# A change to a kernel

A Trainium2 kernel in Tile for eight cores. Each change is traced through the code before it is run; then its result is given, and at the end why.

## The inputs

From the reference program:

~~~python
kernel_name = 'mk_conv_seq_d2_conv_nchw192_914bc8'
~~~

The reference program's inputs, by name, type and shape, before any split over the cores:

~~~text
x: bfloat16 [8, 192, 64, 64]
L0_conv_ln_w: bfloat16 [192]
L0_conv_ln_b: bfloat16 [192]
L0_conv_in_proj_w: bfloat16 [384, 192]
L0_conv_conv_w: bfloat16 [192, 1, 3, 3]
L0_conv_conv_b: bfloat16 [192]
L0_conv_x_proj_w: bfloat16 [4, 20, 192]
L0_conv_dt_proj_w: bfloat16 [4, 192, 12]
L0_conv_dt_proj_b: bfloat16 [4, 192]
L0_conv_A_log: bfloat16 [4, 192, 4]
L0_conv_Ds: bfloat16 [4, 192]
L0_conv_out_norm_w: bfloat16 [192]
L0_conv_out_norm_b: bfloat16 [192]
L0_conv_out_proj_w: bfloat16 [192, 192]
L1_conv_g_w: bfloat16 [96, 192]
L1_conv_g_b: bfloat16 [96]
L1_conv_theta_w: bfloat16 [96, 192]
L1_conv_theta_b: bfloat16 [96]
L1_conv_phi_w: bfloat16 [96, 192]
L1_conv_phi_b: bfloat16 [96]
L1_conv_W_w: bfloat16 [192, 96]
L1_conv_W_b: bfloat16 [192]
~~~

## The kernel

This version passes the check below. Parts that the changes do not touch are left out, as marked.

~~~python
from contextlib import ExitStack
import ml_dtypes
import numpy as np
from concourse import mybir
from concourse.kernels.custom_comms.mesh import tile_mesh_allgather_device
BF = mybir.dt.bfloat16
F32 = mybir.dt.float32
I32 = mybir.dt.int32
AF = mybir.ActivationFunctionType
OP = mybir.AluOpType
AX = mybir.AxisListType
ET = mybir.EngineType
SLOTS = [0, 2, 1, 3]
S_MAX, S_MIN = 1e36, 1e-25
def input_shard_spec():
    return {"x": (("core_a", "core_b", "hbm"), None, None, None)}
def _consts():
    c = {}
    c["ident"] = np.eye(128)
    c["ones"] = np.ones((128, 256)) / 192.0
    rep = np.zeros((128, 4, 128))
    for s in range(4):
        for n in range(4):
            for d in range(32):
                rep[32 * s + d, s, 32 * n + d] = 1
    c["rep"] = rep.reshape(128, 512)
    ssum = np.zeros((128, 32))
    for n in range(4):
# ... lines 29 to 39 left out
    c["blk"] = blk
    ua = np.zeros((128, 4, 64))
    for j in range(4):
        for s in range(2):
            for d in range(32):
                ua[32 * j + d, j, 32 * s + d] = 1
    c["ua"] = ua.reshape(128, 256)
    ub = np.zeros((128, 2, 2, 64))
    for h in range(2):
# ... lines 49 to 54 left out
def kernel(tc, ins, outs):
# ... lines 56 to 58 left out
    W = {
# ... lines 60 to 63 left out
    mm = nc.tensor.matmul
    top = ExitStack()
    P = top.enter_context(tc.sbuf_pool(name="pers", bufs=1))
    PS = top.enter_context(tc.psum_pool(name="psb", bufs=3))
    PSY = top.enter_context(tc.psum_pool(name="psy", bufs=2))
    def big():
        return PS.tile([128, 1024], F32, name="big")
    cs_ = _consts()
    call = np.concatenate([cs_[k] for k in cs_], axis=1).astype(bf)
    ctile = P.tile([128, call.shape[1]], BF, name="consts")
    C = {}
# ... lines 75 to 79 left out
    ones = C["ones"].rearrange("p (s m) -> p s m", s=2)
    rep = C["rep"].rearrange("p (k m) -> p k m", k=4)
    selbc = C["selbc"].rearrange("p (k m) -> p k m", k=4)
    ua = C["ua"].rearrange("p (k m) -> p k m", k=4)
    ub = C["ub"].rearrange("p (h j m) -> p h j m", h=2, j=2)
    uA = P.tile([128, 4096], BF, name="uA")
    uB = P.tile([128, 2048], BF, name="uB")
    xdbl = P.tile([128, 4096], BF, name="xdbl")
    zdram = nc.dram_tensor("zscratch", [6, 128, 1024], BF)
    wx = P.tile([128, 2, 128], BF, name="wx")
    wth = P.tile([128, 2, 96], BF, name="wth")
    wph = P.tile([128, 2, 96], BF, name="wph")
    wg = P.tile([128, 2, 96], BF, name="wg")
    wwT = P.tile([128, 192], BF, name="wwT")
    wdt = P.tile([128, 6, 4, 32], BF, name="wdt")
    V1 = P.tile([128, 56], F32, name="V1")
    Aneg = P.tile([128, 24], F32, name="Aneg")
    VA = P.tile([128, 2, 8], F32, name="VA")
    VAb = P.tile([128, 2, 8], BF, name="VAb")
    V3 = P.tile([96, 2], F32, name="V3")
    V3b = P.tile([96, 2], BF, name="V3b")
    eps = P.tile([128, 1], F32, name="eps")
    rbias = P.tile([128, 2], F32, name="rbias")
    ibias = P.tile([128, 2], F32, name="ibias")
    zbias = P.tile([128, 6], F32, name="zbias")
    dsum = P.tile([128, 2], F32, name="dsum")
    wow = P.tile([128, 6, 192], BF, name="wow")
    wob = P.tile([128, 6, 192], BF, name="wob")
    dselA = P.tile([128, 128], BF, name="dselA")
    dselB = P.tile([128, 2, 64], BF, name="dselB")
    def full_mm(os_, w, cs, rAs, rB, hs=(0, 1)):
        for o, rA in zip(os_, rAs):
            mm(o, w[:, 0, cs], rA, start=True, stop=False)
        for o, h in zip(os_, hs):
            hr = slice(64 * h, 64 * h + 64)
            mm(o, w[hr, 1, cs], rB[hr, :], start=False, stop=True)
    def halves(p):
        return [p[:, 0:512], p[:, 512:1024]]
    ysball = P.tile([128, 6144], BF, name="ysball")
    ysb = [ysball[:, 1024 * j : 1024 * j + 1024] for j in range(6)]
    xhA = [ysball[:, 2048 + 1024 * i : 3072 + 1024 * i].rearrange("p (h l) -> p h l", h=2) for i in range(4)]
    xhB_ = P.tile([128, 2048], BF, name="xhB")
    xhB = [xhB_[:, 512 * i : 512 * i + 512] for i in range(4)]
    win = P.tile([128, 2, 384], BF, name="win")
    xdram = nc.dram_tensor("xscratch", [4, 8, 4096], BF)
    QB = top.enter_context(tc.sbuf_pool(name="bc", bufs=1))
    Bs = [QB.tile([128, 4096], BF, name=f"B{s}") for s in range(4)]
    Cs = [QB.tile([128, 4096], BF, name=f"C{s}") for s in range(4)]
    QD = top.enter_context(tc.sbuf_pool(name="dt", bufs=2))
    top_manual = ExitStack()
    top_manual.enter_context(tc.manual_schedule(engines={ET.PE, ET.Activation, ET.DVE, ET.Pool, ET.SP}))
    xdV = Bs[2]
    uAV = uA[:].rearrange("p (h w) -> p w h", h=64)
    uBV = uB[:].rearrange("p (h w) -> p w h", h=32)
    def order(flat, vert, s, c):
        return flat[:, 512 * c : 512 * c + 512] if s < 2 else vert[:, 8 * c : 8 * c + 8, :]
    def xd(s, c):
        return order(xdbl, xdbl[:].rearrange("p (h w) -> p w h", h=64), s, c)
    def bc_pe(s, w, c2, copy):
        p = big()
        for e in range(2):
            mm(p[:, 512 * e : 512 * e + 512], selbc[:, 2 * s + w, :], xd(s, 2 * c2 + e), start=True, stop=True)
        copy((Bs, Cs)[w][s][:, 1024 * c2 : 1024 * c2 + 1024], p[:])
    with tc.sbuf_pool(name="pre1", bufs=1) as Q1, tc.sbuf_pool(name="pre", bufs=2) as Q:
        xA, xB, warm = Bs[1], Cs[1][:, 0:2048], Cs[1][:, 2048:2560]
        diag = Cs[2][:, 0:2304].rearrange("p (a t m) -> p a t m", a=2, t=9)
        t_in = [Bs[3][:, 256 * m : 256 * m + 256] for m in range(3)]
        t_q = [Bs[3][:, 768 + 256 * m : 1024 + 256 * m] for m in range(3)]
        winr = Bs[3][:, 1536:2304].rearrange("p (s m) -> p s m", s=2)
        t_w = Bs[3][:, 2304:2496].rearrange("p (s m) -> p s m", s=2)
        t_or = Bs[3][:, 2496:2880].rearrange("p (s m) -> p s m", s=2)
        S3 = Bs[3][0:2, 2880:2976]
        wzrep = Cs[3][:, 0:1536].rearrange("p (s j q d) -> p s j q d", s=2, j=6, q=4)
        wo_t = [Cs[3][:, 1536 + 768 * a : 2304 + 768 * a].rearrange("p (j q d) -> p j q d", j=6, q=4) for a in range(2)]
        wdup = Cs[3][:, 3072:3328].rearrange("p (s m) -> p s m", s=2)
        wo_r = [t.rearrange("p (j c) -> p j c", j=6) for t in (Cs[3][:, 3328:4096], Bs[3][:, 2976:3744])]
        xAh = xA[:].rearrange("p (h l) -> p h l", h=2)
        xvh = xv[0:128, :].rearrange("p (h l) -> p h l", h=2)
        nc.vector.memset(warm, 0.0)
        nc.vector.memset(eps[:], 1e-5)
        nc.scalar.dma_start(out=ctile[:, 0:384], in_=nc.inline_tensor(call[:, 0:384].copy(), name="cst")[:, :])
        cst = nc.inline_tensor(call[:, 384:].copy(), name="cst2")
        S2 = Q1.tile([8, 256], BF, name="S2")
# ... lines 163 to 175 left out
        cw_r = Q1.tile([128, 2, 9], BF, name="cw_r")
# ... lines 177 to 179 left out
        nc.sync.dma_start(out=cw_r[64:128, 1, :], in_=cw[128:192, :])
        nc.scalar.preload_act_table_set("natural_log_exp_and_others")
        nc.sync.dma_start(out=ctile[:, 384:], in_=cst[:, :])
        t_x = Q1.tile([128, 256], BF, name="t_x")
        t_dt = Q1.tile([128, 2, 4, 32], BF, name="t_dt")
        S1 = Q1.tile([56, 128], BF, name="S1")
        AL = Q1.tile([56, 128], BF, name="AL")
        cwf = Q1.tile([128, 2, 9], F32, name="cwf")
        padA = Q1.tile([128, 66, 66], BF, name="padA")
        padB = Q1.tile([128, 34, 66], BF, name="padB")
        nc.gpsimd.memset(t_x[:], 0.0)
        nc.gpsimd.memset(t_dt[:], 0.0)
        nc.gpsimd.memset(S1[:], 0.0)
        nc.gpsimd.memset(wdt[:], 0.0)
        for t, n in ((padA, 66), (padB, 34)):
            nc.gpsimd.memset(t[:, :, 0:1], 0.0)
# ... lines 196 to 221 left out
        def tr(o, i):
            n = i.shape[0]
            nc.tensor.transpose(o, i, ident[0:n, 0:n])
        def small():
            return PSY.tile([128, 512], F32, name="sm", tag="y")
        def put(t, rows, dst, col, dup=nc.vector.tensor_copy, evac=nc.vector.tensor_copy):
            if dup:
                dup(t[0:rows, 192:256], t[0:rows, 128:192])
            pb = small()[:].bitcast(BF)
            tr(pb[:, 0:rows], t[0:rows, 0:128])
            tr(pb[:, 128 : 128 + rows], t[0:rows, 128:256])
            evac(
                dst[:, :, col : col + rows], pb[:, 0:256].rearrange("p (s m) -> p s m", s=2)[:, :, 0:rows]
            )
        allm = slice(0, 128)
        fill = []
        mub, cA, cB, sA, sB, rsd = {}, {}, {}, {}, {}, {}
        def M(i):
            p = big()
            full_mm(halves(p), ones, allm, [xAh[:, h, 512 * i : 512 * i + 512] for h in range(2)], xB[:, 512 * i : 512 * i + 512])
            mub[i] = Q.tile([128, 2, 512], BF, name="mub")
            nc.scalar.copy(mub[i][:].rearrange("p h c -> p (h c)"), p[:])
        def S(i):
            cA[i] = Q.tile([128, 2, 512], BF, name="cA", bufs=3)
            cB[i] = Q.tile([128, 512], BF, name="cB", bufs=3)
            sA[i] = Q.tile([128, 2, 512], BF, name="sA")
            sB[i] = Q.tile([128, 512], BF, name="sB")
            for h in range(2):
                hr = slice(64 * h, 64 * h + 64)
                nc.vector.tensor_tensor(cB[i][hr, :], xB[hr, 512 * i : 512 * i + 512], mub[i][hr, h, :], OP.subtract)
            nc.gpsimd.tensor_tensor(sB[i][:], cB[i][:], cB[i][:], OP.mult)
            nc.vector.tensor_tensor(cA[i][:], xAh[:, :, 512 * i : 512 * i + 512], mub[i][:], OP.subtract)
            nc.vector.tensor_tensor(sA[i][:], cA[i][:], cA[i][:], OP.mult)
        def V(i):
            p = big()
            full_mm(halves(p), ones, allm, [sA[i][:, 0, :], sA[i][:, 1, :]], sB[i])
            lv = Q.tile([128, 1024], F32, name="lv")
            rsd[i] = Q.tile([128, 2, 512], BF, name="rs")
            nc.scalar.activation(lv[:], p[:], AF.Ln, bias=eps[:])
            nc.scalar.activation(rsd[i][:].rearrange("p h c -> p (h c)"), lv[:], AF.Exp, scale=-0.5)
        def H(i):
            nc.vector.tensor_tensor(xhA[i], cA[i][:], rsd[i][:], OP.mult)
            for h in range(2):
                hr = slice(64 * h, 64 * h + 64)
                nc.vector.tensor_tensor(xhB[i][hr, :], cB[i][hr, :], rsd[i][hr, h, :], OP.mult)
        def I(i):
            pa = big()
            full_mm(halves(pa), win, slice(0, 128), [xhA[i][:, 0, :], xhA[i][:, 1, :]], xhB[i])
            nc.scalar.activation(
                padA[:, 1:65, 1:65].rearrange("p (h r) c -> p h r c", h=2)[:, :, 8 * i : 8 * i + 8, :],
                pa[:].rearrange("p (h r c) -> p h r c", h=2, r=8),
                AF.Identity,
                bias=ibias[:, 0:1],
            )
            pb = small()
# ... lines 277 to 284 left out
        def halo():
            pb = small()
            full_mm([pb[0:64, 0:64]], win, slice(128, 192), [xhA[0][:, 1, 0:64]], xhB[0][:, 0:64], (1,))
            full_mm([pb[64:128, 0:64]], win, slice(128, 192), [xhA[3][:, 0, 448:512]], xhB[3][:, 448:512], (0,))
            nc.vector.tensor_scalar(padB[0:64, 33, 1:65], pb[0:64, 0:64], ibias[0:64, 1:2], None, OP.add)
            nc.vector.tensor_scalar(padB[64:128, 0, 1:65], pb[64:128, 0:64], ibias[64:128, 1:2], None, OP.add)
        def vecs(r):
            nc.vector.tensor_copy(S2[0:r, 192:256], S2[0:r, 128:192])
            pb = small()[:].bitcast(BF)
            tr(pb[:, 0:r], S2[0:r, 0:128])
            tr(pb[:, 8 : 8 + r], S2[0:r, 128:256])
            nc.vector.tensor_copy(VAb[:, :, 0:r], pb[:, 0:16].rearrange("p (a b) -> p a b", a=2)[:, :, 0:r])
            nc.vector.tensor_copy(VA[:, :, 0:r], VAb[:, :, 0:r])
        def w_in(m, eng=nc.vector):
            if m < 2:
                put(t_in[m], 128, winr, 128 * m)
            else:
                put(t_in[m], 128, winr, 128 * m, None, nc.scalar.copy)
            ms = slice(128 * m, 128 * m + 128)
            for s in range(2):
                eng.tensor_scalar(win[:, s, ms], winr[:, s, ms], VA[:, s, 0:1], None, OP.mult)
# ... lines 306 to 318 left out
        def w_zrep():
            t = wzrep
            for s in range(2):
                nc.gpsimd.tensor_copy(
                    t[:, s], winr[:, s, 192:384].rearrange("p (j d) -> p j d", j=6).unsqueeze(2).to_broadcast([128, 6, 4, 32])
                )
        def b_z():
            t = wzrep
            p = small()
            for j in range(6):
                mm(p[:, j : j + 1], t[:, 0, j].rearrange("p q d -> p (q d)"), VAb[:, 0, 1:2], start=j == 0, stop=False, skip_group_check=True)
            for j in range(6):
                mm(p[:, j : j + 1], t[0:64, 1, j].rearrange("p q d -> p (q d)"), VAb[0:64, 1, 1:2], start=False, stop=j == 5, skip_group_check=True)
            nc.scalar.copy(zbias[:], p[:, 0:6])
        def taps(a):
            for t9 in range(9):
                nc.gpsimd.tensor_scalar(diag[:, a, t9, :], ident[:], cwf[:, a, t9 : t9 + 1], None, OP.mult)
        def w_x():
            put(t_x, 128, wx, 0, None, nc.scalar.copy)
        def w_dt():
            pb = small()[:].bitcast(BF)
            tr(pb[:, 0:128], t_dt[:, 0, :, :].rearrange("p k r -> p (k r)"))
            tr(pb[:, 128:192], t_dt[0:64, 1, :, :].rearrange("p k r -> p (k r)"))
            for s, k in enumerate(SLOTS):
                rs = slice(32 * k, 32 * k + 32)
                nc.scalar.copy(wdt[rs, :, s, :], pb[rs, 0:192].rearrange("p (j d) -> p j d", j=6))
        def w_a():
            nc.gpsimd.tensor_copy(
                S1[32:56, :].rearrange("p (n d) -> p n d", n=4), AL[32:56, :].rearrange("p (d n) -> p n d", n=4)
            )
            pb = small()[:].bitcast(BF)
            tr(pb[:, 0:56], S1[:])
            nc.scalar.copy(V1[:], pb[:, 0:56])
            nc.scalar.activation(Aneg[:], V1[:, 32:56], AF.Exp)
            nc.vector.tensor_scalar(Aneg[:], Aneg[:], -1.0, -1.0e36, OP.mult, OP.max)
        def w_vec():
            pb = small()[:].bitcast(BF)
            tr(pb[0:96, 0:2], S3)
            nc.scalar.copy(V3b[:], pb[0:96, 0:2])
            nc.gpsimd.tensor_copy(V3[:], V3b[:])
            pb = small()[:].bitcast(BF)
            tr(pb[0:96, 0:128], t_w[:, 0, :])
            tr(pb[0:96, 128:192], t_w[0:64, 1, :])
            nc.scalar.copy(wwT[0:96, :], pb[0:96, 0:192])
        def w_q(m):
            put(t_q[m], 96, (wth, wph, wg)[m], 0, None, nc.scalar.copy)
        def w_rb():
            for a in range(2):
                p = small()
                if a == 0:
                    mm(p[:, 0:1], wwT[0:96, 0:128], V3b[:, 1:2], start=True, stop=True)
                else:
                    for h in range(2):
                        mm(p[64 * h : 64 * h + 64, 0:1], wwT[0:96, 128:192], V3b[:, 1:2], start=True, stop=True)
                nc.scalar.activation(rbias[:, a : a + 1], p[:, 0:1], AF.Identity, bias=VA[:, a, 3:4])
        def w_d():
            nc.vector.reduce_sum(dsum[:], VA[:, :, 4:8], axis=AX.X)
            nc.gpsimd.tensor_scalar(dselA[:], ident[:], dsum[:, 0:1], None, OP.mult)
            nc.gpsimd.tensor_scalar(dselB[:].rearrange("p h c -> p (h c)"), ident[:], dsum[:, 1:2], None, OP.mult)
        def w_copies():
            for a, rows in ((0, 128), (1, 64)):
                nc.gpsimd.tensor_copy(
                    wo_t[a][0:rows],
                    t_or[0:rows, a, :].rearrange("c (j d) -> c j d", j=6).unsqueeze(2).to_broadcast([rows, 6, 4, 32]),
                )
        def w_out(a):
            rows = (128, 64)[a]
            pb = small()[:].bitcast(BF)
            for j in range(6):
                tr(pb[:, 128 * j : 128 * j + rows], wo_t[a][0:rows, j, :, :].rearrange("c q d -> c (q d)"))
            wo_s = wo_r[a][:, :, 0:rows]
            nc.scalar.copy(wo_s, pb[:, 0:768].rearrange("p (j c) -> p j c", j=6)[:, :, 0:rows])
            for dst, v0 in ((wow, 0), (wob, 6)):
                nc.gpsimd.tensor_tensor(
                    dst[:, :, 128 * a : 128 * a + rows],
                    wo_s,
                    V1[:, v0 : v0 + 6].unsqueeze(2).to_broadcast([128, 6, rows]),
                    OP.mult,
                )
        def conv(a, c2, es=(0, 1)):
            pad, dst = ((padA, uA), (padB, uB))[a]
            p = big()
            for e in es:
                c = 2 * c2 + e
                for t9 in range(9):
                    dy, dx = divmod(t9, 3)
                    mm(
                        p[:, 512 * e : 512 * e + 512],
                        diag[:, a, t9, :],
                        pad[:, 8 * c + dy : 8 * c + dy + 8, dx : dx + 64],
                        start=t9 == 0,
                        stop=t9 == 8,
                    )
                if fill:
                    fill.pop(0)()
            n = 512 * len(es)
            nc.scalar.activation(dst[:, 1024 * c2 : 1024 * c2 + n], p[:, 0:n], AF.Silu, bias=VA[:, a, 2:3])
        def conv_ew(eng, a, r0, nr):
            pad = (padA, padB)[a]
            acc = Q1.tile([128, nr, 64], F32, name=f"acc{a}{r0}")
            for t9 in range(9):
                dy, dx = divmod(t9, 3)
                w, v = cwf[:, a, t9 : t9 + 1], pad[:, r0 + dy : r0 + dy + nr, dx : dx + 64]
                if t9 == 0:
                    eng.tensor_scalar(acc[:], v, w, None, OP.mult)
                else:
                    eng.scalar_tensor_tensor(acc[:], v, w, acc[:], OP.mult, OP.add)
            return acc
        def silu_ew(a, r0, nr, acc):
            dst = (uA, uB)[a]
            nc.scalar.activation(
                dst[:, 64 * r0 : 64 * (r0 + nr)], acc[:].rearrange("p r c -> p (r c)"), AF.Silu, bias=VA[:, a, 2:3]
            )
        def xproj(c2):
            p = big()
            cs = [slice(512 * c, 512 * c + 512) for c in (2 * c2, 2 * c2 + 1)]
            hr = slice(64 * (c2 // 2), 64 * (c2 // 2) + 64)
            for e in range(2):
                mm(p[:, 512 * e : 512 * e + 512], wx[:, 0, :], uA[:, cs[e]], start=True, stop=False)
            for e in range(2):
                c0 = 1024 * (c2 % 2) + 512 * e
                mm(p[:, 512 * e : 512 * e + 512], wx[hr, 1, :], uB[hr, c0 : c0 + 512], start=False, stop=True)
            nc.scalar.copy(xdbl[:, 1024 * c2 : 1024 * c2 + 1024], p[:])
        def col_order(c2):
            nc.vector.tensor_copy(
                xdV[:].rearrange("p (w h) -> p h w", h=64)[:, 16 * c2 : 16 * c2 + 16, :],
                xdbl[:, 1024 * c2 : 1024 * c2 + 1024].rearrange("p (h w) -> p h w", w=64),
            )
        p = big()
        for _ in range(7):
            mm(p[:, 0:512], warm[:, 0:128], warm, start=True, stop=True)
# ... lines 450 to 466 left out
        for t, rows in ((t_x, 128), (t_in[2], 128), (t_q[0], 96), (t_q[1], 96), (t_q[2], 96)):
            nc.gpsimd.tensor_copy(t[0:rows, 192:256], t[0:rows, 128:192])
        H(1)
        V(2)
        S(3)
        taps(0)
        I(1)
        H(2)
        V(3)
        I(2)
        H(3)
        vecs(8)
        w_a()
        I(3)
        halo()
        taps(1)
        w_copies()
        w_d()
        aA = conv_ew(nc.vector, 0, 40, 8)
        aB = conv_ew(nc.vector, 1, 16, 16)
        aA2 = conv_ew(nc.vector, 0, 56, 8)
        fill += [w_x, w_dt]
        conv(0, 0)
        fill += [lambda: w_in(2, nc.gpsimd), w_vec, lambda: (w_zrep(), w_q(0)), lambda: w_q(1), lambda: w_q(2)]
        fill += [lambda: w_out(0), lambda: w_out(1), w_rb, b_z]
        conv(1, 0)
        conv(0, 1)
        silu_ew(0, 40, 8, aA)
        xproj(0)
        conv(0, 2, (0,))
        silu_ew(1, 16, 16, aB)
        xproj(1)
        for w in range(2):
            bc_pe(0, w, 0, nc.vector.tensor_copy)
        conv(0, 3, (0,))
        while fill:
            fill.pop(0)()
        silu_ew(0, 56, 8, aA2)
        nc.scalar.preload_act_table_set("softplus")
        xproj(2)
        xproj(3)
        for w in range(2):
            bc_pe(0, w, 1, nc.vector.tensor_copy)
        for c2 in range(4):
            col_order(c2)
    with tc.sbuf_pool(name="scan", bufs=2) as Q:
        dts, dtus = {}, {}
        units = []
        for j in range(6):
            for s in range(4):
                for n, g in enumerate((1, 0) if s % 2 else (0, 1)):
                    units.append((j, s, g, n))
        NU = len(units)
        def to_dram(ks):
            for k in ks:
                src = xdbl if k % 2 == 0 else xdV
                nc.sync.dma_start(out=xdram[k], in_=src[32 * k + 12 : 32 * k + 20, :])
        def bc(s, w):
            for n in range(4):
                r = 4 * w + n
                nc.sync.dma_start(
                    out=(Bs, Cs)[w][s][32 * n : 32 * n + 32, :], in_=xdram[SLOTS[s], r : r + 1, :].to_broadcast([32, 4096])
                )
        def zgate(j):
            p = big()
            cs = slice(192 + 32 * j, 224 + 32 * j)
            for half in range(2):
                for c in range(2):
                    for q in range(4):
# ... lines 536 to 538 left out
                        if half == 0:
                            mm(o, win[:, 0, cs], xhA[i][:, h, :], start=True, stop=False)
                        else:
                            mm(o, win[hr, 1, cs], xhB[i][hr, :], start=False, stop=True)
            z = Q.tile([128, 1024], BF, name="z", bufs=2)
            nc.scalar.activation(z[:], p[:], AF.Silu, bias=zbias[:, j : j + 1])
            nc.sync.dma_start(out=zdram[j], in_=z[:])
        def soft(j, c2):
            if c2 == 0:
                dts[j] = QD.tile([128, 4096], BF, name="dt")
            p = big()
            for e in range(2):
                c = 2 * c2 + e
                es = slice(512 * e, 512 * e + 512)
                mm(p[0:64, es], wdt[:, j, 0:2, :].rearrange("p s d -> p (s d)"), xd(0, c), start=True, stop=True)
                mm(p[64:128, es], wdt[:, j, 2:4, :].rearrange("p s d -> p (s d)"), xd(2, c), start=True, stop=True)
            nc.scalar.activation(
                dts[j][:, 1024 * c2 : 1024 * c2 + 1024], p[:], AF.Softplus, bias=V1[:, 12 + j : 13 + j]
            )
        def u4(j, c2):
            if c2 == 0:
                dtus[j] = QD.tile([128, 4096], BF, name="dtu")
            p = big()
            for e in range(2):
                c = 2 * c2 + e
                es = slice(512 * e, 512 * e + 512)
                if j < 4:
                    mm(p[0:64, es], ua[:, j, :], order(uA, uAV, 0, c), start=True, stop=True)
                    mm(p[64:128, es], ua[:, j, :], order(uA, uAV, 2, c), start=True, stop=True)
                else:
                    mm(p[0:64, es], ub[:, c // 4, j - 4, :], uB[:, 512 * (c % 4) : 512 * (c % 4) + 512], start=True, stop=True)
                    pv = p[64:128, es].rearrange("p (w h) -> p w h", w=8)
                    for hh in range(2):
                        mm(
                            pv[:, :, 32 * hh : 32 * hh + 32],
                            ub[:, hh, j - 4, :],
                            uBV[:, 8 * c : 8 * c + 8, :],
                            start=hh == 0,
                            stop=hh == 1,
                            skip_group_check=True,
                        )
            nc.scalar.copy(dtus[j][:, 1024 * c2 : 1024 * c2 + 1024], p[:])
        def dtu0(c2):
            if c2 == 0:
                dtus[0] = QD.tile([128, 4096], BF, name="dtu")
            p = big()
            for e in range(2):
                c = 2 * c2 + e
                es = slice(512 * e, 512 * e + 512)
                mm(p[0:64, es], ua[:, 0, :], order(uA, uAV, 0, c), start=True, stop=True)
                mm(p[64:128, es], ua[:, 0, :], order(uA, uAV, 2, c), start=True, stop=True)
            cs = slice(1024 * c2, 1024 * c2 + 1024)
            nc.vector.tensor_tensor(dtus[0][:, cs], p[:], dts[0][:, cs], OP.mult)
        def dtu(j, c2):
            cs = slice(1024 * c2, 1024 * c2 + 1024)
            nc.vector.tensor_tensor(dtus[j][:, cs], dtus[j][:, cs], dts[j][:, cs], OP.mult)
        bt, at, ht, hct, yps = {}, {}, {}, {}, {}
        def load(u):
            j, s, g, n = units[u]
            bt[u] = Q.tile([128, 2048], BF, name="b", bufs=5)
            src = dtus[j][32 * s : 32 * s + 32, 2048 * g : 2048 * g + 2048]
            for m in range(4):
                q = nc.gpsimd if u < 2 and m > 1 else nc.sync
                q.dma_start(out=bt[u][32 * m : 32 * m + 32, :], in_=src)
        def decay(u):
            j, s, g, n = units[u]
            at[u] = Q.tile([128, 2048], F32, name="a", bufs=3)
            for c2 in range(2):
                p = big()
                for e in range(2):
                    l0 = 2048 * g + 1024 * c2 + 512 * e
                    mm(p[:, 512 * e : 512 * e + 512], rep[:, s, :], dts[j][:, l0 : l0 + 512], start=True, stop=True)
                col = 6 * SLOTS[s] + j
                nc.scalar.activation(
                    at[u][:, 1024 * c2 : 1024 * c2 + 1024], p[:], AF.Exp, scale=Aneg[:, col : col + 1]
                )
        def bmul(u, eng=nc.gpsimd):
            j, s, g, n = units[u]
            eng.tensor_tensor(bt[u][:], bt[u][:], Bs[s][:, 2048 * g : 2048 * g + 2048], OP.mult)
        def scan(u):
            j, s, g, n = units[u]
            rev = s % 2 == 1
            ht[u] = Q.tile([128, 2048], BF, name="h", bufs=3)
            st = slice(None, None, -1) if rev else slice(None)
            if n == 0:
                init = 0.0
            else:
                init = ht[u - 1][:, 0:1] if rev else ht[u - 1][:, 2047:2048]
            nc.vector.tensor_tensor_scan(ht[u][:, st], at[u][:, st], bt[u][:, st], init, OP.mult, OP.add)
        def cmul(u):
            j, s, g, n = units[u]
            eng = nc.gpsimd if u % 3 == 1 and u > 6 else nc.vector
            eng.tensor_tensor(bt[u][:], ht[u][:], Cs[s][:, 2048 * g : 2048 * g + 2048], OP.mult)
        def ysum(u):
            j, s, g, n = units[u]
            hc = bt[u]
            if s == 0 and n == 0:
                yps[j] = [PSY.tile([128, 512], F32, name=f"yp{c}", tag="y") for c in range(2)]
                for c in range(2):
                    for q in range(4):
                        l0 = 1024 * q + 512 * c
                        if j < 4:
                            w, r = dselA[:, 32 * j : 32 * j + 32], uA[:, l0 : l0 + 512]
                        else:
                            w = dselB[:, q // 2, 32 * (j - 4) : 32 * (j - 4) + 32]
                            r = uB[:, l0 % 2048 : l0 % 2048 + 512]
                        mm(yps[j][c][32 * q : 32 * q + 32, :], w, r, start=True, stop=False, skip_group_check=True)
            yp = yps[j]
            last = s == 3 and n == 1
            if s < 2:
                for c in range(2):
                    for qq in range(2):
# ... lines 651 to 658 left out
                        )
            else:
                hv = hc[:].rearrange("p (w h) -> p h w", w=32)
                for c in range(2):
# ... lines 663 to 671 left out
                        )
            if last:
                for c in range(2):
                    o = ysb[j][:, 512 * c : 512 * c + 512]
                    if j == 5 and c == 1:
                        nc.vector.tensor_copy(o, yp[c][:])
                    else:
                        nc.scalar.copy(o, yp[c][:])
        extra = {u: [] for u in range(-4, NU + 2)}
        for k in range(3):
            extra[9 + 4 * k] += [lambda k=k: (zgate(2 * k), zgate(2 * k + 1))]
        for j in range(1, 6):
            b0 = 8 * (j - 1)
            extra[b0 + 1] += [lambda j=j: (u4(j, 0), u4(j, 1))]
            extra[b0 + 2] += [lambda j=j: (u4(j, 2), u4(j, 3))]
            extra[b0 + 3] += [lambda j=j: [soft(j, c) for c in range(4)]]
            extra[b0 + 5] += [lambda j=j: (dtu(j, 0), dtu(j, 1))]
            extra[b0 + 6] += [lambda j=j: (dtu(j, 2), dtu(j, 3))]
        extra[0] += [lambda: [bc_pe(0, 1, c2, ac) for c2 in (2, 3)]]
        extra[0] += [lambda: bc(2, 1)]
        extra[1] += [lambda: bc(3, 0)]
        extra[2] += [lambda: bc(3, 1)]
        x1A, x1B = Cs[2], uB
        x1Ah = x1A[:].rearrange("p (h l) -> p h l", h=2)
        th = Bs[3][0:97, :].rearrange("p (i h c) -> p i h c", i=4, h=2)
        ph = uA[0:97, :].rearrange("p (i h c) -> p i h c", i=4, h=2)
        gT = xdbl[:, 0 : 32 * 97].rearrange("p (m o) -> p m o", o=97)
        def A1(h, i):
            return x1A[:, 2048 * h + 512 * i : 2048 * h + 512 * i + 512]
        def B1(i):
            return x1B[:, 512 * i : 512 * i + 512]
        yc = [Cs[0][:, 1024 * j : 1024 * j + 1024] for j in range(4)] + [Bs[1][:, 1024 * j : 1024 * j + 1024] for j in range(2)]
        sq = [Bs[1][:, 2048 + 1024 * j : 3072 + 1024 * j] for j in range(2)] + [
            Cs[1][:, 1024 * j : 1024 * j + 1024] for j in range(4)
        ]
        lv = Bs[2][:, 0:2048].bitcast(F32)
        rs_ = Bs[2][:, 2048:3072]
        mub = Bs[2][:, 3072:4096]
        st = {}
        mus, vars_, pas, pbs = {}, {}, {}, {}
        def reload():
            st["xA"], st["xB"] = dts[4], Bs[0][:, 2048:4096]
            st["zs"] = [dtus[4][:, 1024 * j : 1024 * j + 1024] for j in range(4)]
            st["zs"] += [Bs[0][:, 1024 * j : 1024 * j + 1024] for j in range(2)]
            for j in range(6):
                nc.sync.dma_start(out=st["zs"][j], in_=zdram[j])
            nc.sync.dma_start(out=st["xA"][:], in_=xv[0:128, :])
            for h in range(2):
                nc.sync.dma_start(out=st["xB"][64 * h : 64 * h + 64, :], in_=xv[128:192, 2048 * h : 2048 * h + 2048])
        def shift(i):
            zs = st["zs"]
            c = i % 2
            cs = slice(512 * c, 512 * c + 512)
            hq = [(h, slice(32 * (2 * h + i // 2), 32 * (2 * h + i // 2) + 32)) for h in range(2)]
            xa = st["xA"][:].rearrange("p (h l) -> p h l", h=2)[:, :, 512 * i : 512 * i + 512]
            xb = st["xB"][:, 512 * i : 512 * i + 512]
            p = big()
            for h, qs in hq:
                mm(p[:, 512 * h : 512 * h + 512], ident, xa[:, h, :], start=True, stop=False)
            for j in range(6):
                for h, qs in hq:
                    mm(p[:, 512 * h : 512 * h + 512], wob[qs, j, 0:128], zs[j][qs, cs], start=False, stop=j == 5)
            nc.scalar.copy(xa, p[:].rearrange("p (h l) -> p h l", h=2))
            p = big()
            for h, qs in hq:
                hs = slice(64 * h, 64 * h + 64)
                mm(p[hs, 512 * h : 512 * h + 512], ident[:, hs], xb, start=True, stop=False)
            for j in range(6):
                for h, qs in hq:
                    hs = slice(64 * h, 64 * h + 64)
                    mm(p[hs, 512 * h : 512 * h + 512], wob[qs, j, 128:192], zs[j][qs, cs], start=False, stop=j == 5)
            for h, qs in hq:
                hs = slice(64 * h, 64 * h + 64)
                nc.scalar.copy(xb[hs, :], p[hs, 512 * h : 512 * h + 512])
        def mean(js):
            if js[0] == 0:
                p = big()
                for c in range(2):
                    mus[c] = p[:, 512 * c : 512 * c + 512]
            for c in range(2):
                for j in js:
                    mm(mus[c], C["blk"], ysb[j][:, 512 * c : 512 * c + 512], start=j == 0, stop=j == 5)
            if js[-1] == 5:
                for c in range(2):
                    nc.scalar.copy(mub[:, 512 * c : 512 * c + 512], mus[c])
        def cut(c):
            return slice(512 * c, 512 * c + 512)
        def center(c, act):
            cs = cut(c)
            for j in range(6):
                nc.vector.tensor_tensor(yc[j][:, cs], ysb[j][:, cs], mub[:, cs], OP.subtract)
                if j in act:
                    nc.scalar.activation(sq[j][:, cs], yc[j][:, cs], AF.Square)
                else:
                    nc.vector.tensor_tensor(sq[j][:, cs], yc[j][:, cs], yc[j][:, cs], OP.mult)
        def gate(c, gp):
            for j in range(6):
                eng = nc.gpsimd if j in gp else nc.vector
                eng.tensor_tensor(ysb[j][:, cut(c)], yc[j][:, cut(c)], st["zs"][j][:, cut(c)], OP.mult)
        def var(c):
            cs = cut(c)
            v = PSY.tile([128, 512], F32, name="var", tag="y")
            for j in range(6):
                mm(v[:], C["blk"], sq[j][:, cs], start=j == 0, stop=j == 5)
            nc.scalar.activation(lv[:, cs], v[:], AF.Ln, bias=eps[:])
            nc.scalar.activation(rs_[:, cs], lv[:, cs], AF.Exp, scale=-0.5)
        def scale(c):
            for j in JO:
                nc.vector.tensor_tensor(ysb[j][:, cut(c)], ysb[j][:, cut(c)], rs_[:, cut(c)], OP.mult)
        def tiles(c):
            for i in (c, c + 2):
                for h in range(2):
                    q = 2 * h + i // 2
                    yield i, h, slice(32 * q, 32 * q + 32)
        def startA(c):
            for i in (c, c + 2):
                pas[i] = big()
                for h in range(2):
                    xa = st["xA"][:, 2048 * h + 512 * i : 2048 * h + 512 * i + 512]
                    mm(pas[i][:, 512 * h : 512 * h + 512], ident, xa, start=True, stop=False)
        def startB(c):
            p = big()
            for n, i in enumerate((c, c + 2)):
                pbs[i] = p[:, 512 * n : 512 * n + 512]
                for h in range(2):
                    hs = slice(64 * h, 64 * h + 64)
                    xb = st["xB"][:, 512 * i : 512 * i + 512]
                    mm(pbs[i][hs, :], ident[:, hs], xb, start=True, stop=False, skip_group_check=True)
        def projA(c, w, src, stop):
            for j in JO:
                for i, h, qs in tiles(c):
                    o = pas[i][:, 512 * h : 512 * h + 512]
                    mm(o, w[qs, j, 0:128], src[j][qs, cut(c)], start=False, stop=stop and j == 2)
        def projB(c, w, src, stop):
            for j in JO:
                for i, h, qs in tiles(c):
                    o = pbs[i][64 * h : 64 * h + 64, :]
                    mm(o, w[qs, j, 128:192], src[j][qs, cut(c)], start=False, stop=stop and j == 2, skip_group_check=True)
        JO = (3, 4, 5, 0, 1, 2)
        def residA(c):
            for n, i in enumerate((c, c + 2)):
                o, p = x1Ah[:, :, 512 * i : 512 * i + 512], pas[i][:].rearrange("p (h l) -> p h l", h=2)
                if n == 0:
                    nc.scalar.copy(o, p)
                else:
                    nc.vector.tensor_copy(o, p)
        def residB(c):
            nc.vector.tensor_copy(B1(c), pbs[c])
            nc.scalar.copy(B1(c + 2), pbs[c + 2])
        def heads(i):
            p, p2 = big(), big()
            a = [A1(0, i), A1(1, i)]
            for w, pp in ((wth, p), (wph, p2)):
# ... lines 825 to 832 left out
            g = [PSY.tile([128, 512], F32, name="g", tag="y") for h in range(2)]
            for part in range(2):
                for m in range(4):
                    ms = slice(128 * m, 128 * m + 128)
                    for h in range(2):
                        hr = slice(64 * h, 64 * h + 64)
                        o = g[h][:, 96 * m : 96 * m + 96]
                        if part == 0:
                            mm(o, a[h][:, ms], wg[:, 0, :], start=m == 0, stop=False, skip_group_check=True)
                        else:
                            mm(o, B1(i)[hr, ms], wg[hr, 1, :], start=False, stop=m == 3, skip_group_check=True)
            for h in range(2):
                t0 = 8 * i + 4 * h
                o, p = gT[:, t0 : t0 + 4, 0:96], g[h][:, 0:384].rearrange("p (m o) -> p m o", m=4)
                if h:
                    nc.scalar.copy(o, p)
                else:
                    nc.vector.tensor_copy(o, p)
        extra[41] += [reload, lambda: nc.gpsimd.memset(gT[:, :, 96:97], 1.0)]
        extra[44] += [lambda: nc.scalar.preload_act_table_set("natural_log_exp_and_others")]
        late = {43: [1], 44: [3]}
        dv, ac = nc.vector.tensor_copy, nc.scalar.copy
        for c2 in range(4):
            soft(0, c2)
            dtu0(c2)
            if c2 % 2 == 1:
                load(c2 // 2)
            if c2 == 1:
                to_dram((2, 1, 3))
        load(2)
        bc(1, 1)
        bc(2, 0)
        decay(0)
        bmul(0, nc.vector)
        bc_pe(0, 0, 2, ac)
        bc_pe(0, 0, 3, ac)
        decay(1)
        for c2 in (2, 3, 0, 1):
            bc_pe(1, 0, c2, ac)
        while fill:
            fill.pop(0)()
        for u in range(NU):
            for f in extra[u]:
                f()
            if u + 3 < NU:
                load(u + 3)
            if u + 2 < NU:
                decay(u + 2)
                bmul(u + 2)
            scan(u)
            if u == 0:
                bmul(1, nc.vector)
            cmul(u)
            if u >= 1:
                ysum(u - 1)
            for i in late.get(u, ()):
                shift(i)
            if u == 46:
                mean(range(5))
        ysum(NU - 1)
        mean([5])
        startA(0)
        projA(0, wob, st["zs"], False)
# ... lines 896 to 918 left out
    with tc.sbuf_pool(name="att2", bufs=2) as Q, tc.sbuf_pool(name="att3", bufs=1) as Q1:
        thf, phf = Bs[3][0:97, :], uA[0:97, :]
        sums = Q1.tile([128, 32], F32, name="sums")
        smm = Q1.tile([128, 2], F32, name="smm")
        everys = {}
        def key(n):
            return 8 * (0, 2, 1, 3)[n // 8] + n % 8
        CH = [(256 * c, (0, 1)) for c in range(6)] + [(256 * c, (h,)) for c in (6, 7) for h in range(2)]
        def scores(c, b, kk):
            c0, hs = CH[c]
            w = 256 * len(hs)
            nk = 1024 // w
            p = big()
            for e in range(nk):
                m = key(b * nk + e)
# ... lines 934 to 940 left out
            e_ = Q.tile([128, 1024], BF, name="e", bufs=4)
            nc.scalar.activation(e_[:], p[:], AF.Exp)
            return e_
        def values(yq, c, b, e_):
            ns = 2 * len(CH[c][1])
            nk, w = 8 // ns, 128 * ns
            for e in range(nk):
                n = b * nk + e
                for s in range(ns):
                    mm(
                        yq[:, 128 * s : 128 * s + 97],
                        e_[:, w * e + 128 * s : w * e + 128 * s + 128],
                        gT[:, key(n), :],
                        start=n == 0 and s == 0,
                        stop=n == 31,
                        skip_group_check=True,
                    )
        def norm(c, yq):
# ... lines 959 to 963 left out
            rc = Q.tile([128, 4], F32, name="rc")
            nc.vector.reciprocal(rc[:, 0:ns], sm)
            yn = Q.tile([128, 4, 96], BF, name="yn")
            nc.vector.tensor_tensor(
                yn[:, 0:ns, :], yv[:, :, 0:96], rc[:, 0:ns].unsqueeze(2).to_broadcast([128, ns, 96]), OP.mult
            )
            return yn
        def flip(c, yq, yn):
            ns = 2 * len(CH[c][1])
            yb = yq[:].bitcast(BF)
            for s in range(ns):
                nc.tensor.transpose(yb[0:96, 128 * s : 128 * s + 128], yn[:, s, :], ident[:])
            yt = Q.tile([96, 512], BF, name="yt")
            nc.vector.tensor_copy(yt[:, 0 : 128 * ns], yb[0:96, 0 : 128 * ns])
            return yt
        def outA(c, o, yt, mine):
            c0, hs = CH[c]
            w = 256 * len(hs)
            mm(o[:, 0:w], wwT[0:96, 0:128], yt[:, 0:w], start=True, stop=True)
            nc.vector.scalar_tensor_tensor(
                mine[:, 0:w].rearrange("p (h l) -> p h l", l=256),
                o[:, 0:w].rearrange("p (h l) -> p h l", l=256),
                rbias[:, 0:1],
                x1Ah[:, hs[0] : hs[-1] + 1, c0 : c0 + 256],
                OP.add,
                OP.add,
            )
        def outB(c, o, yt, mine):
            c0, hs = CH[c]
            w = 256 * len(hs)
            for n, h in enumerate(hs):
                mm(o[64 * h : 64 * h + 64, 0:256], wwT[0:96, 128:192], yt[:, 256 * n : 256 * n + 256], start=True, stop=True)
            rs = slice(64 * hs[0], 64 * hs[-1] + 64)
            nc.vector.scalar_tensor_tensor(
                mine[rs, w : w + 256], o[rs, 0:256], rbias[rs, 1:2], x1B[rs, c0 : c0 + 256], OP.add, OP.add
            )
            if len(hs) == 1:
                nc.gpsimd.memset(mine[64 - 64 * hs[0] : 128 - 64 * hs[0], w : w + 256], 0.0)
        def send(c, mine, flagged):
            c0, hs = CH[c]
            w = 256 * len(hs) + 256
            if flagged:
# ... lines 1006 to 1008 left out
                nc.vector.tensor_scalar(mine[:, w + 1 : w + 2], smm[:, 1:2], S_MIN, None, OP.is_lt)
            else:
                nc.vector.memset(mine[:, w : w + 2], 0.0)
            every = Q.tile([128, 8, w + 2], BF, name=f"every{w}")
            everys[c] = every
            tile_mesh_allgather_device(tc, every[:], mine[:, 0 : w + 2], "R p f -> S p R f", replica_groups=[list(range(8))])
            for n, h in enumerate(hs):
                l0 = 2048 * h + c0
                q2 = nc.scalar if c == len(CH) - 1 else nc.sync
                nc.sync.dma_start(
                    out=ov[:, 0:128, l0 : l0 + 256].rearrange("b c l -> c b l"), in_=every[:, :, 256 * n : 256 * n + 256]
# ... lines 1020 to 1024 left out
        def attend(kk, check):
            LAG = 2
# ... lines 1027 to 1029 left out
            with tc.manual_schedule(engines={ET.PE, ET.Activation}):
                for t in range(len(steps) + LAG + 16):
# ... lines 1032 to 1036 left out
                    if 0 <= v < len(steps):
                        c, b = steps[v]
                        if b == 0:
                            yqs[c] = PSY.tile([128, 512], F32, name="yq", tag="y")
                        values(yqs[c], c, b, es.pop(v))
                        if b == 8 * len(CH[c][1]) - 1:
                            late = c >= len(CH) - 2
                            def s1(c=c):
                                st[c] = {"yn": norm(c, yqs[c]), "mine": Q.tile([128, 770], BF, name="mine")}
                            def s2(c=c):
                                st[c]["yt"] = flip(c, yqs[c], st[c]["yn"])
                            def s3(c=c, late=late):
                                st[c]["o"] = big() if late else None
                                outA(c, st[c]["o"][:, 0:512] if late else yqs[c][:], st[c]["yt"], st[c]["mine"])
                            def s4(c=c, late=late):
                                outB(c, st[c]["o"][:, 512:1024] if late else yqs[c][:], st[c]["yt"], st[c]["mine"])
                                send(c, st[c]["mine"], check and c == len(CH) - 1)
# ... lines 1054 to 1056 left out
        fl = Q1.tile([128, 2], BF, name="fl")
        fint = Q1.tile([1, 1], I32, name="fint")
# ... lines 1059 to 1064 left out
        with tc.If(bad > 0):
            nc.gpsimd.memset(ph[96:97, :, :, :], 1.0)
            mx = Q1.tile([128, 32, 4], F32, name="mx")
# ... lines 1068 to 1079 left out
            nm = Q1.tile([128, 32], BF, name="nm")
            mxr = Q1.tile([128, 32], F32, name="mxr")
# ... lines 1082 to 1086 left out
            nmT = Q1.tile([32, 128], BF, name="nmT")
# ... lines 1088 to 1092 left out
~~~

## The check

Each version is built for the chip and then run in the instruction-level simulator with its race detector on. The run must end, and the outputs must be finite and agree with the reference within bounds. A version can fail by a data race, a semaphore race, a deadlock, NaN or inf, wrong values, a read of memory that it has not written, or a refusal by the build. The simulator fills memory that was never written with NaN and refuses most reads of bytes that still belong to an earlier tile. Tile gives a tile its slot at its first write; tiles of one tag take their slots in the order in which the code first writes them, while other ready work may be reordered; a deadlock over slots is found when the kernel is built.

## Change 1, to the kernel above

~~~diff
--- before.py
+++ after.py
@@ -140,7 +140,40 @@
         for e in range(2):
             mm(p[:, 512 * e : 512 * e + 512], selbc[:, 2 * s + w, :], xd(s, 2 * c2 + e), start=True, stop=True)
         copy((Bs, Cs)[w][s][:, 1024 * c2 : 1024 * c2 + 1024], p[:])
-    with tc.sbuf_pool(name="pre1", bufs=1) as Q1, tc.sbuf_pool(name="pre", bufs=2) as Q:
+    dts, dtus = {}, {}
+    ROW, COL = ((0, 0),), ((2, 1),)
+    def soft0(c2, parts=ROW + COL):
+        if 0 not in dts:
+            dts[0] = QD.tile([128, 4096], BF, name="dt")
+        p = big()
+        for e in range(2):
+            for s, b in parts:
+                mm(
+                    p[64 * b : 64 * b + 64, 512 * e : 512 * e + 512],
+                    wdt[:, 0, s : s + 2, :].rearrange("p s d -> p (s d)"),
+                    xd(s, 2 * c2 + e),
+                    start=True,
+                    stop=True,
+                )
+        rs = slice(64 * parts[0][1], 64 * parts[-1][1] + 64)
+        nc.scalar.activation(dts[0][rs, 1024 * c2 : 1024 * c2 + 1024], p[rs, :], AF.Softplus, bias=V1[rs, 12:13])
+    def dtu0(c2, parts=ROW + COL):
+        if 0 not in dtus:
+            dtus[0] = QD.tile([128, 4096], BF, name="dtu")
+        p = big()
+        for e in range(2):
+            for s, b in parts:
+                mm(
+                    p[64 * b : 64 * b + 64, 512 * e : 512 * e + 512],
+                    ua[:, 0, :],
+                    order(uA, uAV, s, 2 * c2 + e),
+                    start=True,
+                    stop=True,
+                )
+        rs = slice(64 * parts[0][1], 64 * parts[-1][1] + 64)
+        cs = slice(1024 * c2, 1024 * c2 + 1024)
+        nc.vector.tensor_tensor(dtus[0][rs, cs], p[rs, :], dts[0][rs, cs], OP.mult)
+    with tc.sbuf_pool(name="pre", bufs=2) as Q, tc.sbuf_pool(name="pre1", bufs=1) as Q1:
         xA, xB, warm = Bs[1], Cs[1][:, 0:2048], Cs[1][:, 2048:2560]
         diag = Cs[2][:, 0:2304].rearrange("p (a t m) -> p a t m", a=2, t=9)
         t_in = [Bs[3][:, 256 * m : 256 * m + 256] for m in range(3)]
@@ -482,35 +515,32 @@
         taps(1)
         w_copies()
         w_d()
+        aB = conv_ew(nc.vector, 1, 16, 16)
         aA = conv_ew(nc.vector, 0, 40, 8)
-        aB = conv_ew(nc.vector, 1, 16, 16)
-        aA2 = conv_ew(nc.vector, 0, 56, 8)
         fill += [w_x, w_dt]
         conv(0, 0)
         fill += [lambda: w_in(2, nc.gpsimd), w_vec, lambda: (w_zrep(), w_q(0)), lambda: w_q(1), lambda: w_q(2)]
         fill += [lambda: w_out(0), lambda: w_out(1), w_rb, b_z]
         conv(1, 0)
         conv(0, 1)
+        xproj(0)
+        silu_ew(1, 16, 16, aB)
+        conv(0, 2, (0,))
+        xproj(1)
+        nc.scalar.preload_act_table_set("softplus")
+        soft0(0, ROW)
+        soft0(1, ROW)
+        bc_pe(0, 0, 0, nc.vector.tensor_copy)
+        bc_pe(0, 0, 1, nc.vector.tensor_copy)
+        dtu0(0, ROW)
+        dtu0(1, ROW)
+        col_order(0)
+        col_order(1)
+        conv(0, 3)
         silu_ew(0, 40, 8, aA)
-        xproj(0)
-        conv(0, 2, (0,))
-        silu_ew(1, 16, 16, aB)
-        xproj(1)
-        for w in range(2):
-            bc_pe(0, w, 0, nc.vector.tensor_copy)
-        conv(0, 3, (0,))
-        while fill:
-            fill.pop(0)()
-        silu_ew(0, 56, 8, aA2)
-        nc.scalar.preload_act_table_set("softplus")
         xproj(2)
         xproj(3)
-        for w in range(2):
-            bc_pe(0, w, 1, nc.vector.tensor_copy)
-        for c2 in range(4):
-            col_order(c2)
     with tc.sbuf_pool(name="scan", bufs=2) as Q:
-        dts, dtus = {}, {}
         units = []
         for j in range(6):
             for s in range(4):
@@ -578,17 +608,6 @@
                             skip_group_check=True,
                         )
             nc.scalar.copy(dtus[j][:, 1024 * c2 : 1024 * c2 + 1024], p[:])
-        def dtu0(c2):
-            if c2 == 0:
-                dtus[0] = QD.tile([128, 4096], BF, name="dtu")
-            p = big()
-            for e in range(2):
-                c = 2 * c2 + e
-                es = slice(512 * e, 512 * e + 512)
-                mm(p[0:64, es], ua[:, 0, :], order(uA, uAV, 0, c), start=True, stop=True)
-                mm(p[64:128, es], ua[:, 0, :], order(uA, uAV, 2, c), start=True, stop=True)
-            cs = slice(1024 * c2, 1024 * c2 + 1024)
-            nc.vector.tensor_tensor(dtus[0][:, cs], p[:], dts[0][:, cs], OP.mult)
         def dtu(j, c2):
             cs = slice(1024 * c2, 1024 * c2 + 1024)
             nc.vector.tensor_tensor(dtus[j][:, cs], dtus[j][:, cs], dts[j][:, cs], OP.mult)
@@ -607,7 +626,8 @@
                 p = big()
                 for e in range(2):
                     l0 = 2048 * g + 1024 * c2 + 512 * e
-                    mm(p[:, 512 * e : 512 * e + 512], rep[:, s, :], dts[j][:, l0 : l0 + 512], start=True, stop=True)
+                    ks = slice(0, 64) if u < 4 else slice(0, 128)
+                    mm(p[:, 512 * e : 512 * e + 512], rep[ks, s, :], dts[j][ks, l0 : l0 + 512], start=True, stop=True)
                 col = 6 * SLOTS[s] + j
                 nc.scalar.activation(
                     at[u][:, 1024 * c2 : 1024 * c2 + 1024], p[:], AF.Exp, scale=Aneg[:, col : col + 1]
@@ -687,10 +707,12 @@
             extra[b0 + 3] += [lambda j=j: [soft(j, c) for c in range(4)]]
             extra[b0 + 5] += [lambda j=j: (dtu(j, 0), dtu(j, 1))]
             extra[b0 + 6] += [lambda j=j: (dtu(j, 2), dtu(j, 3))]
-        extra[0] += [lambda: [bc_pe(0, 1, c2, ac) for c2 in (2, 3)]]
-        extra[0] += [lambda: bc(2, 1)]
-        extra[1] += [lambda: bc(3, 0)]
-        extra[2] += [lambda: bc(3, 1)]
+        extra[0] += [lambda: [soft0(c2, COL) for c2 in (0, 1)]]
+        extra[0] += [lambda: bc(2, 0), lambda: [bc_pe(1, 0, c2, ac) for c2 in (2, 3)]]
+        extra[1] += [lambda: [bc_pe(0, 1, c2, ac) for c2 in (2, 3)], lambda: bc(2, 1)]
+        extra[1] += [lambda: [bc_pe(1, 0, c2, ac) for c2 in (0, 1)]]
+        extra[2] += [lambda: [dtu0(c2, COL) for c2 in (0, 1)], lambda: bc(3, 0)]
+        extra[3] += [lambda: bc(3, 1)]
         x1A, x1B = Cs[2], uB
         x1Ah = x1A[:].rearrange("p (h l) -> p h l", h=2)
         th = Bs[3][0:97, :].rearrange("p (i h c) -> p i h c", i=4, h=2)
@@ -852,29 +874,34 @@
         extra[44] += [lambda: nc.scalar.preload_act_table_set("natural_log_exp_and_others")]
         late = {43: [1], 44: [3]}
         dv, ac = nc.vector.tensor_copy, nc.scalar.copy
-        for c2 in range(4):
-            soft(0, c2)
-            dtu0(c2)
-            if c2 % 2 == 1:
-                load(c2 // 2)
-            if c2 == 1:
-                to_dram((2, 1, 3))
+        load(0)
+        nc.scalar.preload_act_table_set("softplus")
+        soft0(2)
+        soft0(3)
+        dtu0(2)
+        dtu0(3)
+        load(1)
+        to_dram((2,))
         load(2)
+        col_order(2)
+        col_order(3)
         bc(1, 1)
-        bc(2, 0)
-        decay(0)
-        bmul(0, nc.vector)
-        bc_pe(0, 0, 2, ac)
-        bc_pe(0, 0, 3, ac)
-        decay(1)
-        for c2 in (2, 3, 0, 1):
-            bc_pe(1, 0, c2, ac)
+        to_dram((1, 3))
+        bmul(0)
         while fill:
             fill.pop(0)()
+        decay(0)
+        decay(1)
+        for c2 in (2, 3):
+            bc_pe(0, 0, c2, ac)
+        for c2 in (0, 1):
+            bc_pe(0, 1, c2, ac)
         for u in range(NU):
             for f in extra[u]:
                 f()
-            if u + 3 < NU:
+            if u == 2:
+                load(4)
+            if u + 3 < NU and u != 1:
                 load(u + 3)
             if u + 2 < NU:
                 decay(u + 2)
~~~

### Trace

1. Hunks in order.
 - `soft0`/`dtu0` with `ROW`/`COL` are new: partition halves of `dts[0]`/`dtus[0]`, tags "dt"/"dtu" of QD, PSUM tag "big". `dts, dtus` move up.
 - Pools `pre` and `pre1` swap places.
 - The tail of the pre phase is reordered. `aA2` goes, `conv(0, 3)` takes both halves, the `fill` drain goes, and `col_order(2)`, `col_order(3)` leave.
 - The old `dtu0` is removed.
 - `decay` uses partitions 0:64 for u < 4.
 - `extra[0..3]` are redistributed (Bs, Cs, xdV).
 - The prologue and the load schedule are rewritten; `load(4)` moves from u=1 to u=2.

2. Is all of uA and uB still written before it is read?
 - `conv(0,0)` and `conv(0,1)` write uA columns 0:2048. `conv(0,2,(0,))` writes 2048:2560. `silu_ew(0, 40, 8, aA)` writes 64*40=2560 up to 3072. `conv(0, 3)` writes 3072:4096.
 - uB gets 0:1024 from `conv(1,0)` and 1024:2048 from `silu_ew(1,16,16,aB)`, which stands before `xproj(1)`.
 - `xproj(0)` needs uA 0:1024 and uB[0:64, 0:1024]; both are there. `xproj(2)` and `xproj(3)` follow all writers. No hole is left by dropping `aA2`.

3. What does `fill` still hold when the pools close?
 - On the printed lines it has two items before `conv(0,0)`, which pops `w_x` and `w_dt`. Nine more follow.
 - `conv(1,0)` pops `w_in(2)` and `w_vec`; `conv(0,1)` pops zrep/q0 and q1; `conv(0,2,(0,))` pops q2; `conv(0,3)` pops `w_out(0)` and `w_out(1)`.
 - `w_rb` and `b_z` remain and run in the scan block through the surviving `while fill`. Do they touch a closed pool or a rebound name? `Q` and `mub` are rebound there, but `w_rb` uses wwT, V3b, VA and rbias, and `b_z` uses wzrep, VAb and zbias. Both take PSUM from PSY, which is open.
 - wzrep lies in `Cs[3][:, 0:1536]`, whose overwriter `bc(3, 1)` is now in `extra[3]`, after the drain. zbias is first read by `zgate` at `extra[9]`. The two "y" slots are free again before `ysum(0)` at u=1.
 - Lines 450-466 are left out; extra entries there would be popped first, push the others back and lengthen the drain, so the pop count leans on there being none.

4. `soft0(0, ROW)` and `soft0(1, ROW)`: are the operands ready and legal?
 - wdt comes from `w_dt`, popped in `conv(0,0)`; V1 from `w_a()`. xdbl columns 0:2048 come from `xproj(0)` and `xproj(1)`, and `xd(0, 0..3)` reads exactly 0:2048.
 - The output is p[0:64], two 512-column fp32 banks. The activation reads `p[rs, :]` with rs=0:64 and bias `V1[0:64, 12:13]`, so unwritten p[64:128] is not read.
 - For COL, rs = slice(64, 128), and the matmul writes p[64:128] with `xd(2, c)`, a vertical view over all of xdbl. COL first runs in `soft0(2)`, after `xproj(3)`.

5. `dtu0` ROW 0 and 1 read uA 0:2048, complete by `conv(0,1)`. The product takes `p[rs]` in PSUM and `dts[0][rs, cs]` in SBUF, same start partition, a single PSUM input. The Trainium skill allows VectorE at most one tensor input from PSUM, so this is legal.

6. Does `decay` read an unwritten lower half of dts[0]?
 - Units 0..3 have s=0,0,1,1. rep is nonzero only at rows 32s+d, which is 0:64 for s=0 and 1, so `ks = slice(0, 64)` loses nothing and avoids NaN times zero.
 - `decay(4)` is issued at u=2 with 128 rows; `soft0(c2, COL)` for columns 0:2048 ran at u=0, and columns 2048:4096 were written whole by `soft0(2)` and `soft0(3)`. The boundary at u < 4 fits.

7. Loads of dtus[0].
 - `load(0)`: rows 0:32, columns 0:2048, from ROW 0 and 1. `load(1)` and `load(2)`: columns 2048:4096, after `dtu0(2)` and `dtu0(3)`. `load(3)` at u=0: rows 32:64, columns 0:2048, ROW.
 - `load(4)`: rows 64:96, columns 0:2048, needs COL; `extra[2]` runs `dtu0(c2, COL)` before `if u == 2: load(4)`. `load(5)` follows in the same trip, and u=1 is skipped, so no unit is loaded twice.
 - Five "b" slots: tile 5 takes tile 0's, whose last reader `ysum(0)` was issued at u=1. `bmul(4)` comes after `load(4)` in trip 2. No cycle appears.

8. Is xdV (Bs[2]) overwritten too early?
 - `col_order(0)` and `(1)` run in the pre phase, reading xdbl 0:2048; `(2)` and `(3)` run after `xproj(3)`. Then `to_dram((1, 3))` reads xdV.
 - `bc(2, 0)`, which writes Bs[2] from xdram[SLOTS[2]=1], is in `extra[0]`, behind both. `bc(1, 1)` reads xdram[2], and `to_dram((2,))` (source xdbl, k even) precedes it. `bc(3, ·)` reads xdram[3], already written. These accesses are tracked, and the program order is the right one.

9. First reads of Bs and Cs.
 - `bmul(0)`: Bs[0] 0:2048, by `bc_pe(0,0,0..1)` in pre. `bmul(1, nc.vector)`: 2048:4096, by the prologue's c2 2,3.
 - `bmul(2)` at u=0 needs Bs[1] 2048:4096, from `extra[0]`; `bmul(3)` at u=1 needs 0:2048, from `extra[1]`.
 - `cmul(0)` uses Cs[0] 0:2048 (prologue), `cmul(1)` the rest (`extra[1]`). `cmul(2)` uses Cs[1] from `bc(1,1)`. `cmul(4)` uses `bc(2,1)`. `bmul(6)` at u=4 uses `bc(3,0)` from `extra[2]`; `cmul(6)` uses `bc(3,1)` from `extra[3]`.
 - Old contents: xA in Bs[1] was last read in S, diag in Cs[2] by `conv(0,3)`, wo_r in Bs[3] by `w_out(1)`; all earlier.

10. Slots and order.
 - dt and dtu tiles 0 and 1 fit two slots. dtu tile 2 is written at u=9, after `load(7)` at u=4; dt tile 2 at u=11, after `decay(7)` at u=5.
 - Swapping the pools moves addresses only. `load(0)` may land on old `pre` tiles, whose readers are earlier in order; scan's 61,440 bytes exceed the pre phase's printed tiles, and pre1 loses one accumulator.
 - On ACT, Silu follows the first softplus preload. The Trainium skill states that a load is placed before every activation that needs one. DVE holds aB and aA ahead of the new copies, and neither depends on them, so no in-order cycle forms.

11. Nothing failing was found. The riskiest new access is the lower half of dtus[0] columns 0:2048 by `load(4)`; `extra[2]`'s `dtu0(c2, COL)` ahead of `if u == 2: load(4)` closes it. The half-K `decay` is closed by rep's zero rows. The forecast is a pass, with residual doubt in unseen lines.

Verdict before the run: it passes the check (chance of passing: 87 in 100).

### Result

The version passed the check.

## Why change 1 passed

A near version read memory that it had not written, or went out of bounds:

~~~text
concourse.bass_interp.WorkerFailure: Worker process crashed during simulation: 1 (exit code 1), 2 (exit code 1), 3 (exit code 1), 4 (exit code 1), 5 (exit code 1), 6 (exit code 1), 7 (exit code 1), 8 (exit code 1)
Worker 1 raised RuntimeError: Attempt to read data for sbuf tensor dt_608 (id: 81) accessed memory that's partially uninitialized
(The other workers' errors are in this exception's `raised`, and on stderr.)
~~~

From that version to this one:

~~~diff
--- before.py
+++ after.py
@@ -627,5 +627,6 @@
                 for e in range(2):
                     l0 = 2048 * g + 1024 * c2 + 512 * e
-                    mm(p[:, 512 * e : 512 * e + 512], rep[:, s, :], dts[j][:, l0 : l0 + 512], start=True, stop=True)
+                    ks = slice(0, 64) if u < 4 else slice(0, 128)
+                    mm(p[:, 512 * e : 512 * e + 512], rep[ks, s, :], dts[j][ks, l0 : l0 + 512], start=True, stop=True)
                 col = 6 * SLOTS[s] + j
                 nc.scalar.activation(
~~~

The weak place is the gap between `soft0(c2, ROW)`, which writes only partitions 0:64 of `dts[0]` for columns 0:2048 before the scan, and `decay(0)`, which reads those columns and which the prologue issues before `extra[0]` runs `soft0(c2, COL)`. The rule, from the check's statement and the message, is that a matmul operand's bytes must all have been written, whatever weight multiplies them.

In the near version `decay` read `dts[j][:, l0 : l0 + 512]`, all 128 partitions. Unit 0 has s=0, g=0, so it read columns 0:2048 with partitions 64:128 still empty. The run stopped on "sbuf tensor dt_608 ... partially uninitialized", which fits `name="dt"`; the message does not name the instruction, but the only differing lines are this matmul, and of units 0 to 3 only `decay(0)` reads columns 0:2048 ahead of the COL half, so `decay(0)` is the reader. Zero rows in `rep` do not help there.

Here `ks = slice(0, 64) if u < 4 else slice(0, 128)` cuts both operands to written rows. Units 0 to 3 have s=0 or 1, whose nonzero rows of `rep` are 0:32 and 32:64, so no term is lost. `decay(4)`, the first full read, is issued at u=2, after the COL half at u=0. The parent wrote all 128 partitions in `soft(0, c2)` before any `decay`.

On a chip. No chip run of this version is shown, and a pass in the simulator leaves that open.

The trace in hindsight. The forecast was right. Step 6 decided it: it took the partial tile, the `ks` slice and the first full read at u=2, the same place where the near version stopped. Step 7 did the like for `dtus[0]` and `load(4)`. The closing step credits "rep's zero rows" for closing the half-K `decay`; those rows keep the value right, while the `ks` slice keeps the unwritten rows from being read, as step 6 had it. Step 3's pop count leaned on left-out lines and said so. Step 10's address argument compared the scan pool's total with the printed tiles alone, and the left-out lines may hold more; the result settles that the build found room and that the simulator refused no read for bytes of an earlier tile.

To carry over. When a change fills a tile by partition halves at different times, list every reader issued before the second half and check that its partition slice stops at the written rows; zero weights on unwritten rows do not make the read legal in the simulator.
